# Two-layer GNN kernel: input loads and first layer norm folded into the aggregation loop, attention epilogue moved to a Vector-engine transpose, query block of 480

A Trainium2 kernel in Tile, reviewed for correctness before it was run.

## The reference

~~~python
import numpy as np
import jax
import jax.numpy as jnp
def _softmax(x, axis=-1):
    return jax.nn.softmax(x, axis=axis)
def _gelu(x):
    return jax.nn.gelu(x, approximate=True)
def _silu(x):
    return jax.nn.silu(x)
def _sigmoid(x):
    return jax.nn.sigmoid(x)
def _layernorm(x, axis=-1, eps=1e-5):
    m = jnp.mean(x, axis=axis, keepdims=True)
    v = jnp.var(x, axis=axis, keepdims=True)
    return (x - m) / jnp.sqrt(v + eps)
def _scatter_add(tgt, idx, src, axis=0):
    return tgt.at[idx].add(src)
def _segment_sum(src, seg, n):
    return jax.ops.segment_sum(src, seg, n)
kernel_name = 'mk_adj_preln_d2_adj_128_2a0b0d'
def setup_inputs(seed: int = 0):
    np.random.seed(seed)
    _w = jnp.asarray
    def _rec_inputs():
        import jax
        import jax.numpy as jnp
        _gk = jax.random.key(seed)
        x = -0.000929 + 1 * jax.random.normal(jax.random.fold_in(_gk, 1), (3327, 128), jnp.float32)
        _w = (1.0 + jnp.arange(3327, dtype=jnp.float32)) ** -0.5
        _w = _w / _w.mean()
        _pij = jnp.clip(0.00240457 * _w[:, None] * _w[None, :], 0.0, 1.0)
        _a = jax.random.uniform(jax.random.fold_in(_gk, 2), (3327, 3327)) < _pij
        _af = _a.astype(jnp.float32)
        adj = _af
        return x, adj
    x, adj = _rec_inputs()
    def _L0_gnn_setup():
        import jax, jax.numpy as jnp
        import numpy as np
        N, C_IN, C_OUT = (8192, 128, 128)
        BN_EPS = 1e-05
        EDGE_PROB = 0.004
        key = jax.random.key(seed)
        k1, k2, k3, k4, k5, k6 = jax.random.split(key, 6)
        node_features = jax.random.normal(k1, (N, C_IN), dtype=jnp.float32)
        adjacency_matrix = (jax.random.uniform(k2, (N, N)) < EDGE_PROB).astype(jnp.float32)
        s = 1.0 / np.sqrt(C_IN)
        W_n = jax.random.uniform(k3, (C_OUT, C_IN), jnp.float32, -s, s)
        b_n = jax.random.uniform(k4, (C_OUT,), jnp.float32, -s, s)
        W_c = jax.random.uniform(k5, (C_OUT, C_IN), jnp.float32, -s, s)
        b_c = jax.random.uniform(k6, (C_OUT,), jnp.float32, -s, s)
        gamma = jnp.ones((C_OUT,), jnp.float32)
        beta = jnp.zeros((C_OUT,), jnp.float32)
        return {'node_features': node_features, 'adjacency_matrix': adjacency_matrix, 'W_n': W_n, 'b_n': b_n, 'W_c': W_c, 'b_c': b_c, 'gamma': gamma, 'beta': beta}
    _L0_gnn_all = _L0_gnn_setup()
    _L0_gnn_in = {k: v for k, v in _L0_gnn_all.items() if k in ('W_n', 'b_n', 'W_c', 'b_c', 'gamma', 'beta', )}
    del _L0_gnn_all
    def _L1_gnn_setup():
        import jax, jax.numpy as jnp
        import numpy as np
        N = 1024
        D = 128
        H = 8
        key = jax.random.key(seed)
        ks = jax.random.split(key, 7)
        s = (D * H) ** (-0.5)
        return {'x': jax.random.normal(ks[0], (N, D), dtype=jnp.float32), 'spatial_encoding': jax.random.normal(ks[1], (N, N), dtype=jnp.float32), 'edge_encoding': jax.random.normal(ks[2], (N, N), dtype=jnp.float32), 'Wq': jax.random.normal(ks[3], (D * H, D), dtype=jnp.float32) * s, 'Wk': jax.random.normal(ks[4], (D * H, D), dtype=jnp.float32) * s, 'Wv': jax.random.normal(ks[5], (D * H, D), dtype=jnp.float32) * s, 'Wo': jax.random.normal(ks[6], (D, D * H), dtype=jnp.float32) * s}
    _L1_gnn_all = _L1_gnn_setup()
    _L1_gnn_in = {k: v for k, v in _L1_gnn_all.items() if k in ('Wq', 'Wk', 'Wv', 'Wo', )}
    del _L1_gnn_all
    return {
        "x": x,
        "adj": adj,
        "L0_gnn_W_n": _L0_gnn_in["W_n"],
        "L0_gnn_b_n": _L0_gnn_in["b_n"],
        "L0_gnn_W_c": _L0_gnn_in["W_c"],
        "L0_gnn_b_c": _L0_gnn_in["b_c"],
        "L0_gnn_gamma": _L0_gnn_in["gamma"],
        "L0_gnn_beta": _L0_gnn_in["beta"],
        "L1_gnn_Wq": _L1_gnn_in["Wq"],
        "L1_gnn_Wk": _L1_gnn_in["Wk"],
        "L1_gnn_Wv": _L1_gnn_in["Wv"],
        "L1_gnn_Wo": _L1_gnn_in["Wo"],
    }
def reference(x, adj, L0_gnn_W_n, L0_gnn_b_n, L0_gnn_W_c, L0_gnn_b_c, L0_gnn_gamma, L0_gnn_beta, L1_gnn_Wq, L1_gnn_Wk, L1_gnn_Wv, L1_gnn_Wo):
    import jax
    import jax.numpy as jnp
    def _L0_gnn_ref(node_features, adjacency_matrix, W_n, b_n, W_c, b_c, gamma, beta):
        import jax, jax.numpy as jnp
        import numpy as np
        N, C_IN, C_OUT = (8192, 128, 128)
        BN_EPS = 1e-05
        EDGE_PROB = 0.004
        deg = adjacency_matrix.sum(axis=1, keepdims=True)
        deg = jnp.where(deg == 0, jnp.ones_like(deg), deg)
        agg = adjacency_matrix.T @ node_features / deg
        h = agg @ W_n.T + b_n + node_features @ W_c.T + b_c
        mu = h.mean(axis=0)
        var = ((h - mu) ** 2).mean(axis=0)
        h_norm = (h - mu) * jax.lax.rsqrt(var + BN_EPS)
        return jax.nn.relu(gamma * h_norm + beta)
    def _L1_gnn_ref(x, spatial_encoding, edge_encoding, Wq, Wk, Wv, Wo):
        import jax, jax.numpy as jnp
        import numpy as np
        N = 1024
        D = 128
        H = 8
        n, d = x.shape
        h = Wq.shape[0] // d
        scale = d ** (-0.5)
        q = (x @ Wq.T).reshape(d, n, h)
        k = (x @ Wk.T).reshape(d, n, h)
        v = (x @ Wv.T).reshape(d, n, h)
        a = jnp.einsum('dnh,dmh->dnm', q, k) * scale
        a = a + spatial_encoding + edge_encoding
        a = jax.nn.softmax(a, axis=2)
        out = jnp.einsum('dnm,dmh->dnh', a, v)
        out = out.reshape(n, h * d)
        return out @ Wo.T
    h = jnp.maximum(_layernorm(x, axis=-1), 0.0)
    x = x + _L0_gnn_ref(h, adj, L0_gnn_W_n, L0_gnn_b_n, L0_gnn_W_c, L0_gnn_b_c, L0_gnn_gamma, L0_gnn_beta)
    h = jnp.maximum(_layernorm(x, axis=-1), 0.0)
    x = x + _L1_gnn_ref(h, adj, adj, L1_gnn_Wq, L1_gnn_Wk, L1_gnn_Wv, L1_gnn_Wo)
    return x
~~~

## The kernel before

This version passed the check below.

Parts that the change does not touch are left out, as marked.

~~~python
import math
from contextlib import ExitStack
import concourse.bass as bass
import concourse.tile as tile
from concourse import bass_isa, mybir
from concourse.masks import make_identity
from concourse._compat import with_exitstack
F32 = mybir.dt.float32
F32R = mybir.dt.float32r
I32 = mybir.dt.int32
AF = mybir.ActivationFunctionType
ALU = mybir.AluOpType
AX = mybir.AxisListType
PSUM = bass.MemoryType.PSUM
DRAM = bass.MemoryType.DRAM
N = 3327
D = 128
H = 8
P = 128
NC = 26
T = N * D
NP = NC * P
NB = 512
QB = 476
G = 4
EPS = 1e-5
HALF = 0.5 / math.sqrt(D)
SAFE = 30.0
SU = NC // 2
WC = 18
CH = 4 * NP // D
NG = D // G
DOUBLE = (3, 7, 11)
PARTS = (3, 5, 6, 7, 8)
def pieces(r):
    return [(p0, p1) for p0, p1 in ((0, r // 16 * 16), (r // 16 * 16, r)) if p1 > p0]
@with_exitstack
def tile_two_layer_gnn(
    ctx: ExitStack,
    tc: tile.TileContext,
    x: bass.AP,
    adj: bass.AP,
    adjT: bass.AP,
    WnT: bass.AP,
    WcT: bass.AP,
    b_n: bass.AP,
    b_c: bass.AP,
    gamma: bass.AP,
    beta: bass.AP,
    WqT: bass.AP,
    WkT: bass.AP,
    WvT: bass.AP,
    WoT: bass.AP,
    out: bass.AP,
):
    nc = tc.nc
# ... lines 57 to 59 left out
    }))
    blocks = [(n0, min(NB, N - n0)) for n0 in range(0, N, NB)]
    qblocks = [(n0, min(QB, NP - n0)) for n0 in range(0, NP, QB)]
    const = ctx.enter_context(tc.tile_pool(name="const", bufs=1))
    dram = ctx.enter_context(tc.tile_pool(name="dram", bufs=1, space=DRAM))
    TP = T + P
    qT = dram.tile([2 * H, TP], F32, name="qT")
    kT = dram.tile([2 * H, TP], F32, name="kT")
    sT = dram.tile([1, T + H], F32, name="sT")
    v1 = dram.tile([TP, H + 1], F32, name="v1")
    att = dram.tile([TP, H], F32, name="att")
    wd = dram.tile([NC - WC, P, NP], F32, name="wd")
    xd = dram.tile([NP, D], F32, name="xd")
    hd = dram.tile([P, NP], F32, name="hd")
    adjr = adjT.rearrange("(p c) n -> p c n", c=NC)
    v1b = v1[:T].rearrange("(d n) h -> d (n h)", n=N)
    attb = att[:T].rearrange("(d n) h -> d n h", n=N)
    atr = att.rearrange("(n u) h -> n (u h)", u=D)
    ident = const.tile([P, P], F32, name="ident")
    make_identity(nc, ident)
    ones = const.tile([P, P], F32, name="ones")
    nc.vector.memset(ones, 1.0)
    ov = const.tile([P, D, H + 1], F32, name="ov")
    nc.gpsimd.memset(ov, 1.0)
    zeros = const.tile([P, H], F32, name="zeros")
    nc.gpsimd.memset(zeros, 0.0)
    nc.gpsimd.dma_start(att[T:, :], zeros)
    eps = const.tile([P, 1], F32, name="eps")
    nc.vector.memset(eps, EPS)
    wqk = [const.tile([P, H * D], F32, name=n) for n in ("wq", "wk", "wv")]
    wo = const.tile([P, H, D], F32, name="wo")
    amax = const.tile([P, NC], F32, name="amax")
    norm = const.tile([1, 4], F32, name="norm")
    flag = const.tile([1, 1], I32, name="flag")
    low_half = const.tile([P, 2], F32, name="low_half")
    low = low_half[:, 0:1]
    LAG = 3
    PRE = 2
    FROM = [3 * SU] + [LAG + 1] * (NG - 1)
    qkp = ctx.enter_context(tc.tile_pool(name="qk", bufs=1))
    ksp = ctx.enter_context(tc.tile_pool(name="ks", bufs=1))
    def tile_set(x):
        q = qkp.tile([P, NP], F32R, name=f"q{x}")
        k = qkp.tile([P, NC, P], F32R, name=f"k{x}")
        v = qkp.tile([P, G, NC, H + 1], F32, name=f"v{x}")
        nc.vector.memset(v[96:, :, NC - 1, :], 0.0)
        return q, k, v
    sets = [tile_set(x) for x in range(2)]
    def q_loads(q, p0, d, n0=0, n=NP):
        qs = qT[:, bass.ds(d * N + n0, n)].rearrange("(a h) n -> a h n", h=H)
        return [
            (q[p0 + i * H : p0 + (i + 1) * H, n0 : n0 + n].bitcast(F32), qs[i // 2])
            for i in range(4)
        ]
    def k_loads(k, p0, d, n0, n):
        cols = bass.ds(d * N + n0, n)
        return [
            (k[p0 + i * 2 * H : p0 + (i + 1) * 2 * H].bitcast(F32), kT[:, cols])
            for i in range(2)
        ]
    def v_loads(v, d):
        W = NC * (H + 1)
        vd = v1b[bass.ds(d, G), :]
        vs = v.rearrange("p b c h -> p b (c h)")
        return [
            (vs[p0:p1], vd[:, p0 * W : p1 * W].rearrange("b (p w) -> p b w", w=W))
            for p0, p1 in ((0, 112), (112, P - 1))
        ] + [(
            vs[P - 1 : P, :, : W - (H + 1)],
            vd[:, (P - 1) * W :].rearrange("b (o w) -> o b w", o=1),
        )]
    def loads(tiles, d):
        q, k, v = tiles
        def dma(*args):
            return lambda: nc.sync.dma_start(*args)
        def batch(b):
            return d + b if b else d
        qs = [dma(*a) for b in range(G) for a in q_loads(q, 32 * b, batch(b))]
        vv = [dma(*a) for a in v_loads(v, d)]
        todo = []
        for half in range(2):
            ks = ksp.tile([P, NP // 2], F32R, name="ks")
            for b in range(G):
# ... lines 143 to 145 left out
                ]
            todo += vv if half == 0 else []
            todo += [qs.pop(0) for _ in range(2) if qs]
            for c in range(0, NC, 4):
                n = min(4, NC - c)
                def sort(ks=ks, c=c, n=n, half=half):
                    nc.gpsimd.tensor_copy(
# ... lines 153 to 160 left out
    def projection(wk, hj, j, s, e, quick, ov, factor):
        bank = yield
        nc.tensor.matmul(
            bank[:CH], hj, wqk[s][:, e * NB : (e + 1) * NB], start=True, stop=True
        )
        yield
        tok = slice(j * CH * D, (j + 1) * CH * D)
        if s == 2:
# ... lines 169 to 171 left out
            )
            yield
            if e:
                nc.sync.dma_start(
                    v1[tok, :].rearrange("(p u) h -> p u h", u=D), ov[:CH]
                )
            return
        o = wk.tile([P, 2, NB], F32R, name="o")
        factor = 1.0 if s else factor
        if quick:
            nc.scalar.activation(o[:CH, 0], bank[:CH], AF.Copy, scale=factor)
# ... lines 183 to 185 left out
        else:
            f = wk.tile([P, NB], F32, name="pf")
            if s:
                nc.vector.tensor_copy(f[:CH], bank[:CH])
            else:
                nc.vector.tensor_scalar(f[:CH], bank[:CH], factor, None, ALU.mult)
            nc.gpsimd.tensor_copy(o[:CH, 0], f[:CH])
            nc.gpsimd.tensor_tensor(
                o[:CH, 1], f[:CH], o[:CH, 0].bitcast(F32), ALU.subtract
            )
        yield
        for a in range(2):
            g = a * H + e * (H // 2)
            nc.sync.dma_start(
                (qT, kT)[s][g : g + H // 2, tok].rearrange("g (p u) -> p g u", u=D),
                o[:CH, a].bitcast(F32).rearrange("p (h u) -> p h u", u=D),
# ... lines 202 to 206 left out
    def outputs(wk, j):
        r = min(CH, N - j * CH)
        t = wk.tile([P, H, D], F32, name="t4")
        nc.sync.dma_start(
            t[:CH].rearrange("p e j -> p (e j)"), atr[j * CH : (j + 1) * CH, :]
        )
        xj = wk.tile([P, D], F32, name="xj")
        nc.sync.dma_start(xj[:CH], xd[j * CH : (j + 1) * CH, :])
        tT = wk.tile([P, H, P], F32, name="t4")
        def turn(e):
            bank = yield
            pt = bank.rearrange("p (i q) -> p i q", i=4)
            for i in range(4):
                nc.tensor.transpose(pt[:, i, :CH], t[:CH, 4 * e + i, :], ident[:CH, :CH])
            yield
            nc.vector.tensor_copy(tT[:, 4 * e : 4 * e + 4, :CH], pt[:, :, :CH])
            yield
        y = wk.tile([P, D], F32, name="y")
        def last(i):
            bank = yield
            for e in range(4 * i, 4 * i + 4):
                nc.tensor.matmul(
                    bank[:CH, :D], tT[:, e, :CH], wo[:, e, :],
                    start=(e == 4 * i), stop=(e == 4 * i + 3),
                )
            yield
            nc.vector.tensor_add(y[:CH], bank[:CH, :D], y[:CH] if i else xj[:CH])
            yield
            if i:
                for p0, p1 in pieces(r):
                    nc.sync.dma_start(out[j * CH + p0 : j * CH + p1, :], y[p0:p1])
        return [turn(0), turn(1), last(0), last(1)]
    def drive(part, bank=None):
        if bank is not None:
            next(part)
            part.send(bank)
        else:
            next(part, None)
    with tc.tile_pool(name="l0", bufs=1) as l0, tc.tile_pool(
        name="l0adj", bufs=3
    ) as ap, tc.tile_pool(name="l0s", bufs=2) as sp, tc.tile_pool(
        name="l0last", bufs=1
    ) as ll, tc.tile_pool(name="l0p", bufs=1, space=PSUM) as pp:
        xs = ll.tile([P, NC, D], F32, name="xs")
        A = l0.tile([P, NC, D], F32, name="A")
        B = ll.tile([P, NC, P], F32, name="B")
        C = l0.tile([P, NC, P], F32, name="C")
        A2, B2, C2 = (t.rearrange("p c d -> p (c d)") for t in (A, B, C))
        junk = l0.tile([P, N], mybir.dt.bfloat16, name="junk")
        deg = l0.tile([P, NC], F32, name="deg")
        rdeg = l0.tile([P, NC], F32, name="rdeg")
        wn = l0.tile([P, D], F32, name="wn")
        wc = l0.tile([P, D], F32, name="wc")
        cols = l0.tile([P, 4], F32, name="cols")
        bias = l0.tile([P, 1], F32, name="bias")
        acc = [pp.tile([P, NB], F32, name=f"acc{i}") for i in range(len(blocks))]
        aside = pp.tile([P, NB], F32, name="aside")
        xr = x[: (NC - 1) * P, :].rearrange("(c p) d -> p c d", p=P)
        nc.vector.memset(xs[:, NC - 1, :], 0.0)
        nc.sync.dma_start(xs[:, :4, :], xr[:, :4, :])
        for c0, c1 in ((4, 12), (12, NC - 1)):
            nc.scalar.dma_start(xs[:, c0:c1, :], xr[:, c0:c1, :])
        for p0, p1 in pieces(N - (NC - 1) * P):
            nc.scalar.dma_start(
                xs[p0:p1, NC - 1, :], x[(NC - 1) * P + p0 : (NC - 1) * P + p1, :]
            )
        root = l0.tile([P, 1], F32, name="root")
        nc.scalar.activation(root, eps, AF.Sqrt)
        for t, w in zip(wqk, (WqT, WkT, WvT)):
            nc.gpsimd.dma_start(t, w)
        nc.gpsimd.dma_start(wc, WcT)
        for i, b in enumerate((b_n, b_c, gamma, beta)):
            nc.gpsimd.dma_start(cols[:, i : i + 1], b.rearrange("o d -> d o"))
        nc.gpsimd.dma_start(wn, WnT)
        nc.gpsimd.dma_start(wo, WoT.rearrange("(e p) o -> p e o", p=P))
        st = l0.tile([P, NC, 6], F32, name="ln_st")
        mv = l0.tile([P, NC, 2], F32, name="ln_mv")
        sd = l0.tile([P, NC], F32, name="ln_sd")
        rs = l0.tile([P, NC], F32, name="ln_rs")
        mr = l0.tile([P, NC], F32, name="ln_mr")
        def stats(i, root=True):
            cs = range(4 * i, min(NC, 4 * i + 4))
            for c in cs:
                nc.vector.bn_stats(st[:, c, :], xs[:, c, :])
            for c in cs:
                nc.vector.bn_aggr(mv[:, c, :], st[:, c, :])
            if root:
                roots(4 * i, min(NC, 4 * i + 4))
        def roots(c0, c1):
            nc.scalar.activation(sd[:, c0:c1], mv[:, c0:c1, 1], AF.Sqrt, bias=eps)
        def factors(c0, c1):
            nc.vector.reciprocal(rs[:, c0:c1], sd[:, c0:c1])
            nc.vector.scalar_tensor_tensor(
                mr[:, c0:c1], mv[:, c0:c1, 0], -1.0, rs[:, c0:c1], ALU.mult, ALU.mult
            )
        def normalise(i, dst):
            factors(4 * i, min(NC, 4 * i + 4))
            for c in range(4 * i, min(NC, 4 * i + 4)):
                nc.scalar.activation(
                    dst[:, c, :], xs[:, c, :], AF.Relu,
                    bias=mr[:, c : c + 1], scale=rs[:, c : c + 1],
                )
        def turned(i, src, bank):
            n = min(4, NC - 4 * i)
            pt = bank.rearrange("p (i q) -> p i q", i=4)
            for j in range(n):
                nc.tensor.transpose(pt[:, j, :], src[:, 4 * i + j, :], ident)
            return pt[:, :n, :], slice(4 * i, 4 * i + n)
        NQ = (NC + 3) // 4
        stats(0)
        for i in range(NQ):
            if i + 1 < NQ:
                stats(i + 1)
            normalise(i, A)
        def beside(x):
            if x < NQ:
                pt, cs = turned(x, A, aside)
                nc.scalar.copy(B[:, cs, :], pt)
            elif x < 2 * NQ:
                if x == NQ:
                    nc.vector.tensor_add(bias, cols[:, 0:1], cols[:, 1:2])
                n0 = (x - NQ) * NB
                w = min(NB, NP - n0)
                nc.tensor.matmul(
                    aside[:, :w], wc, B2[:, n0 : n0 + w], start=True, stop=True
                )
                nc.scalar.activation(
                    C2[:, n0 : n0 + w], aside[:, :w], AF.Identity, bias=bias
                )
            elif x < 2 * NQ + 4:
                i = x - 2 * NQ
                sq = sp.tile([P, NB], F32, name="sq")
                w = wqk[i // 2][:, i % 2 * NB : (i % 2 + 1) * NB]
                nc.gpsimd.tensor_tensor(sq, w, w, ALU.mult)
                nc.tensor.matmul(aside[:1, :], ones[:, :1], sq, start=True, stop=True)
                nc.vector.tensor_reduce(norm[:, i : i + 1], aside[:1, :], AX.X, ALU.max)
        def spread(i):
            n = min(4, NC - 4 * i)
            cs = slice(4 * i, 4 * i + n)
            z = sp.tile([P, 4], F32, name="z")
            nc.vector.tensor_scalar(z[:, :n], deg[:, cs], 0.0, None, ALU.is_equal)
            nc.vector.tensor_add(deg[:, cs], deg[:, cs], z[:, :n])
            nc.vector.reciprocal(rdeg[:, cs], deg[:, cs])
            dg = sp.tile([P, 4, P], F32, name="dg")
            for j in range(n):
                nc.gpsimd.tensor_scalar(
                    dg[:, j, :], ident, rdeg[:, 4 * i + j : 4 * i + j + 1], None, ALU.mult
                )
            nc.tensor.matmul(
                aside[:, : n * P], ones, dg[:, :n, :].rearrange("p i q -> p (i q)"),
                start=True, stop=True,
            )
            nc.scalar.copy(B2[:, 4 * i * P : (4 * i + n) * P], aside[:, : n * P])
        for c in range(NC):
            a = ap.tile([P, 7 * NB], F32, name="a")
            nc.sync.dma_start(a[:, :N], adj[c * P : (c + 1) * P, :])
            for i, (n0, w) in enumerate(blocks):
                nc.tensor.matmul(
                    acc[i][:, :w], A[:, c, :], a[:, n0 : n0 + w],
                    start=(c == 0), stop=(c == NC - 1),
                )
            nc.scalar.activation(
                junk, a[:, :N], AF.Copy, accum_out=deg[:, c : c + 1]
            )
            nc.vector.tensor_reduce(
                amax[:, c : c + 1], a[:, :N], AX.X, ALU.max, apply_absolute_value=True
            )
            if c >= 1:
                beside(c - 1)
            i = c - 2 * NQ - 5
            if 0 <= i < NQ - 2 and 4 * i + 4 <= c:
                spread(i)
        weights = []
        for n0 in range(0, NB, NB // 2):
            a = ap.tile([P, 7 * NB], F32, name="a")
            a8 = a[:, : 8 * (NB // 2)].rearrange("p (c n) -> p c n", c=8)
            nc.sync.dma_start(a8, adjr[:, WC:, n0 : n0 + NB // 2])
            weights.append((a8, n0, NB // 2))
        def weigh_early():
            a8, n0, w = weights.pop(0)
            nc.scalar.activation(a8, a8, AF.Exp, bias=low, scale=2.0)
            nc.sync.dma_start(wd[:, :, n0 : n0 + w].rearrange("c p n -> p c n"), a8)
        top = l0.tile([P, 1], F32, name="top")
        nc.vector.tensor_reduce(top, amax, AX.X, ALU.max)
        b = l0.tile([1, 6], F32, name="bound")
        for i in range(2):
            nc.vector.tensor_tensor(
                b[:, i : i + 1], norm[:, 2 * i : 2 * i + 1], norm[:, 2 * i + 1 : 2 * i + 2],
                ALU.max,
            )
        nc.vector.tensor_tensor(b[:, 0:1], b[:, 0:1], b[:, 1:2], ALU.mult)
        nc.vector.tensor_scalar(
            b[:, 0:1], b[:, 0:1], (1.001 * D * H * HALF) ** 2, None, ALU.mult
        )
        def set_flag():
            nc.tensor.transpose(aside[:1, :P], top, ident)
            nc.vector.tensor_reduce(b[:, 1:2], aside[:1, :P], AX.X, ALU.max)
            nc.vector.tensor_scalar(b[:, 2:3], b[:, 1:2], -1.0, SAFE / 2, ALU.mult, ALU.add)
            nc.vector.tensor_tensor(b[:, 3:4], b[:, 2:3], b[:, 2:3], ALU.mult)
            nc.vector.tensor_tensor(b[:, 3:4], b[:, 0:1], b[:, 3:4], ALU.is_le)
            nc.vector.tensor_scalar(b[:, 2:3], b[:, 2:3], 0.0, None, ALU.is_ge)
            nc.vector.tensor_tensor(b[:, 2:3], b[:, 2:3], b[:, 3:4], ALU.mult)
            nc.vector.tensor_scalar(flag, b[:, 2:3], -1.0, 1.0, ALU.mult, ALU.add)
            nc.vector.tensor_scalar(b[:, 4:5], b[:, 2:3], 1e30, -1e30, ALU.mult, ALU.add)
            nc.vector.tensor_scalar(b[:, 5:6], b[:, 2:3], HALF, None, ALU.mult)
            nc.tensor.matmul(aside[:, :2], ones[:1, :P], b[:, 4:6], start=True, stop=True)
            nc.vector.tensor_copy(low_half, aside[:, :2])
        bst = l0.tile([P, NQ, 6], F32, name="bn_st")
        bmv = l0.tile([P, 2], F32, name="bn_mv")
        scale = l0.tile([P, 1], F32, name="bn_scale")
        shift = l0.tile([P, 1], F32, name="bn_shift")
# ... lines 418 to 423 left out
        for i, (n0, w) in enumerate(blocks):
            s = slice(n0, n0 + w)
            nc.vector.tensor_tensor(B2[:, s], acc[i][:, :w], B2[:, s], ALU.mult)
            nc.tensor.matmul(acc[i][:, :w], wn, B2[:, s], start=True, stop=True)
            if i >= 1:
                hidden(i - 1)
            if i in (0, 2):
                spread(NQ - 2 + i // 2)
            if i == 3:
                set_flag()
            if i in (4, 6):
                weigh_early()
        hidden(NQ - 1)
        nc.vector.bn_aggr(bmv, bst.rearrange("p i s -> p (i s)"))
        nc.scalar.activation(sd[:, :1], eps, AF.Sqrt)
        nc.scalar.activation(scale, bmv[:, 1:2], AF.Sqrt, bias=eps)
        nc.vector.reciprocal(scale, scale)
        nc.vector.tensor_mul(scale, scale, cols[:, 2:3])
        nc.vector.tensor_mul(shift, bmv[:, 0:1], scale)
# ... lines 443 to 447 left out
        def keep_nodes(cs):
            nc.sync.dma_start(
                xd.rearrange("(c p) d -> p c d", p=P)[:, cs, :], xs[:, cs, :]
            )
        def residual(i):
            pt, cs = turned(i, A, acc[i])
            nc.vector.tensor_add(xs[:, cs, :], xs[:, cs, :], pt)
            if i < 3:
                keep_nodes(cs)
        def second_norm(i, engine):
            for c in range(4 * i, min(NC, 4 * i + 4)):
                engine.tensor_scalar(
                    C[:, c, :], xs[:, c, :], rs[:, c : c + 1], mr[:, c : c + 1],
                    ALU.mult, ALU.add,
                )
        def columns(i, scalar):
            pt, cs = turned(i, C, acc[i])
            if scalar:
                nc.scalar.activation(B[:, cs, :], pt, AF.Relu)
            else:
                nc.vector.tensor_scalar(B[:, cs, :], pt, 0.0, None, ALU.max)
        def keep_columns(i0, i1):
            s = slice(4 * i0 * P, min(NC, 4 * i1) * P)
            nc.gpsimd.dma_start(hd[:, s], B2[:, s])
        def project_now(j, banks):
            todo = projections(sp, B2[:, j * CH : (j + 1) * CH], j, True, ov, low_half[:CH, 1:2])
            for p, b in zip(todo, banks):
                drive(p, b)
# ... lines 476 to 480 left out
        relu(1)
        stats(0, False)
        relu(2)
        roots(0, 4)
        residual(1)
        factors(0, 4)
        second_norm(0, nc.vector)
        columns(0, True)
        relu(3)
        stats(1, False)
        residual(2)
        project_now(0, [acc[j] for j in (6, 5, 4, 0)] + [aside, acc[1]])
        q, k, v = sets[0]
        ks = sets[1][1].rearrange("p c n -> p (c n)")
        for b in range(G):
            for args in k_loads(ks, 32 * b, b, 0, NP):
                nc.sync.dma_start(*args)
        for args in v_loads(v, 0):
            nc.sync.dma_start(*args)
        for i in range(4, NQ):
            relu(i)
        for b in range(G):
            for args in q_loads(q, 32 * b, b, 0, NB):
                nc.scalar.dma_start(*args)
        for i in range(2, NQ):
            if i > 2:
                residual(i)
            stats(i, False)
        nc.gpsimd.dma_start(
            xd.rearrange("(c p) d -> p c d", p=P)[:, 12:, :], xs[:, 12:, :]
        )
        roots(4, NC)
        factors(4, NC)
        for i in range(1, NQ):
            second_norm(i, nc.gpsimd if i % 3 == 0 else nc.vector)
        for i in range(1, NQ):
            columns(i, i % 2 == 0)
        for x, c in enumerate(range(0, NC, 4)):
            n = min(4, NC - c)
            (nc.scalar.copy if x % 2 else nc.gpsimd.tensor_copy)(
                k[:, c : c + n, :],
                ks.bitcast(F32).rearrange("g (p c) -> g c p", c=NC)[:, c : c + n, :],
            )
        keep_columns(0, NQ)
    def weigh(tiles, av, w, e, b, c, first, last):
        nc.tensor.matmul(
            av[32 * b : 32 * b + H + 1, :w], tiles[2][:, b, c, :], e,
            start=first, stop=last,
        )
    def finish(rp, av, d0, n0, w):
        J = 4
        R = -(-w // J)
        avs = rp.tile([P, QB], F32, name="avs")
        nc.vector.tensor_copy(avs[:, : R * J], av[:, : R * J])
        yield
        pt = av[:, : J * G * (H + 1)].rearrange("p (j q) -> p j q", j=J)
        some = ident.rearrange("p (b h) -> p b h", h=32)[:, :, : H + 1]
        for j in range(J):
            nc.tensor.matmul(
                pt[:R, j, :], avs[:, j : j + (R - 1) * J + 1 : J], some, start=True, stop=True
            )
            if j % 2:
                yield
        pv = pt.rearrange("p j (b h) -> p b j h", h=H + 1)
        ri = rp.tile([P, G, J], F32, name="ri")
        nc.vector.tensor_scalar(ri[:R], pv[:R, :, :, H], 1e-30, None, ALU.max)
        nc.vector.reciprocal(ri[:R], ri[:R])
        o = rp.tile([P, G, J, H], F32, name="oq")
        nc.vector.tensor_tensor(
            o[:R], pv[:R, :, :, :H], ri[:R].unsqueeze(3).to_broadcast([R, G, J, H]),
            ALU.mult,
        )
        yield
        r, j = divmod(min(w, N - n0), J)
        nc.sync.dma_start(
            attb[bass.ds(d0, G), n0 : n0 + r * J, :].rearrange(
                "b (p j) h -> p b (j h)", j=J
            ),
            o[:r].rearrange("p b j h -> p b (j h)"),
        )
        if j:
            nc.sync.dma_start(
                attb[bass.ds(d0, G), n0 + r * J : n0 + r * J + j, :].rearrange(
                    "b (o j) h -> o b (j h)", o=1
                ),
                o[r : r + 1, :, :j, :].rearrange("p b j h -> p b (j h)"),
            )
    def rows_of(c):
        return min(P, N - c * P)
    def attention():
        with tc.tile_pool(name="adj", bufs=4) as ap, tc.tile_pool(
            name="adw", bufs=3
        ) as wp, tc.tile_pool(name="wk", bufs=2) as wk, tc.tile_pool(
            name="exf", bufs=6
        ) as fp, tc.tile_pool(name="exd", bufs=4) as ep, tc.tile_pool(
            name="res", bufs=2
        ) as rp, tc.tile_pool(name="psc", bufs=3, space=PSUM) as psc, tc.tile_pool(
            name="pav", bufs=1, space=PSUM
        ) as pav:
            avs2 = [pav.tile([P, NB], F32, name=f"av{x}") for x in range(2)]
            for av in avs2:
                nc.vector.memset(av, 0.0)
            if True:
                steps = [
                    (i, y, s)
                    for i in range(NG) for y in range(len(qblocks)) for s in range(SU)
                ]
                def at(i):
                    return i * G
# ... lines 590 to 592 left out
                for s in range(SU):
                    j, k = (sum(len(x[i]) for x in kinds) for i in range(2))
                    n = 2 if s in DOUBLE else 1
                    kinds.append((
                        [(x // 2, x % 2) for x in range(j, j + 4 - n)],
# ... lines 598 to 600 left out
                for x, (i, y, s) in enumerate(steps):
                    n0, w = qblocks[y]
                    for c, _ in pairs(s)[0]:
                        if (0, i, y, c // 2) not in have:
                            have[0, i, y, c // 2] = None
                            wanted.append((x, 0, i, y, c // 2))
                    for c, _ in pairs(s)[1]:
                        if (1, i, y, c) not in have:
                            have[1, i, y, c] = None
                            wanted.append((x, 1, i, y, c))
                def fetch(x):
                    while wanted and wanted[0][0] <= x:
                        _, kind, i, y, c = wanted.pop(0)
                        n0, w = qblocks[y]
                        if kind:
                            a = wp.tile([P, QB], F32, name="wt")
                            nc.sync.dma_start(a[:, :w], wd[c - WC, :, n0 : n0 + w])
                        else:
                            a = ap.tile([P, 2, QB], F32, name="at")
                            n = min(2, WC - 2 * c)
                            nc.sync.dma_start(
                                a[:, :n, :w], adjr[:, 2 * c : 2 * c + n, n0 : n0 + w]
                            )
                        have[kind, i, y, c] = a
                def product(i, y, c, half):
# ... lines 626 to 628 left out
                    p = psc.tile([P, 2, NB], F32, name="s")
                    for x in range(2):
                        rs = slice(64 * half + 32 * x, 64 * half + 32 * x + 32)
                        nc.tensor.matmul(
                            p[:, x, :we], k[rs, c, :], q[rs, n0 : n0 + we],
                            start=True, stop=True,
                        )
                    return p
# ... lines 637 to 640 left out
                ]
                late = None
                def more_weights(i, y, s):
                    k, phase = divmod(s, 3)
                    if i or y + 1 >= len(qblocks):
                        return
                    n0, w = qblocks[y + 1]
                    c = WC + 2 * k
                    if phase == 0 and k:
                        nc.sync.dma_start(
                            wd[c - 2 - WC : c - WC, :, n0 : n0 + w].rearrange("c p n -> p c n"),
                            have["w"][:, :, :w],
# ... lines 653 to 655 left out
                    if phase == 0:
                        have["w"] = wk.tile([P, 2, QB], F32, name="t4")
                        nc.sync.dma_start(
                            have["w"][:, :, :w], adjr[:, c : c + 2, n0 : n0 + w]
                        )
# ... lines 661 to 668 left out
                def go_on(i, y, s):
# ... lines 670 to 673 left out
                    for j in [1, 2] if i == 0 else [i + 2] if i + 2 < NG else []:
                        if (y, s) != (2 * (j - 1) if i == 0 else 0, 3):
                            continue
                        hj = wk.tile([P, CH], F32, name="hj")
                        nc.sync.dma_start(hj, hd[:, j * CH : (j + 1) * CH])
                        extra.extend(projections(wk, hj, j, False, ov, low_half[:CH, 1:2]))
                    if (y, s) == (2, 12) and i:
                        extra.extend(outputs(wk, i - 1))
                def second(part):
# ... lines 683 to 685 left out
                    n0, w = qblocks[y]
                    av = avs2[(i * len(qblocks) + y) % 2]
                    ps = sum(pairs(s), [])
                    for j in (0, 1) if part == 0 else (2, 3):
                        c, half = ps[j]
                        for x in range(2):
                            weigh(
                                sets[i % 2], av, w, es[j][:, x, :w], 2 * half + x, c,
                                s == 0 and part == 0, s == SU - 1 and part == 1,
                            )
                    if part:
                        waiting.pop(0)
                        if s == SU - 1:
                            ending.append(finish(rp, av, at(i), qblocks[y][0], w))
                def step():
                    for g in ending[:1]:
                        if next(g, g) is g:
                            ending.pop(0)
                def first(x):
                    i, y, s = steps[x]
                    return product(i, y, *pairs(s)[1][0])
                coming = None
                for x, (i, y, s) in enumerate(steps):
                    n0, w = qblocks[y]
# ... lines 710 to 717 left out
                    if x > 1:
                        for args in others[:2]:
                            nc.sync.dma_start(*args)
                        del others[:2]
                    due = len(waiting) == LAG
                    plain, rest = pairs(s)
                    d = ep.tile([P, 3, 2, QB], F32, name="d")
                    es = [d[:, j] for j in range(len(plain))]
                    def add(j, p):
                        c = plain[j][0]
                        nc.vector.scalar_tensor_tensor(
                            d[:, j, :, :w],
                            have[0, i, y, c // 2][:, c % 2, :w]
                            .unsqueeze(1).to_broadcast([P, 2, w]),
                            SAFE / 2, p[:, :, :w], ALU.min, ALU.add,
                        )
                    def weighted(c, p):
                        f = fp.tile([P, 2, QB], F32, name="f")
# ... lines 736 to 738 left out
                        nc.gpsimd.tensor_tensor(
                            f[:, :, :w], f[:, :, :w],
                            have[1, i, y, c][:, :w].unsqueeze(1).to_broadcast([P, 2, w]),
                            ALU.mult,
                        )
# ... lines 744 to 782 left out
    def attention_shifted():
        with tc.tile_pool(name="shq", bufs=1) as shp, tc.tile_pool(
            name="adjs", bufs=2
        ) as ap, tc.tile_pool(name="exs", bufs=4) as ep, tc.tile_pool(
            name="ress", bufs=2
        ) as rp, tc.tile_pool(name="pscs", bufs=3, space=PSUM) as psc, tc.tile_pool(
            name="pavs", bufs=1, space=PSUM
        ) as pav:
            avs2 = [pav.tile([P, NB], F32, name=f"avs{x}") for x in range(2)]
# ... lines 792 to 795 left out
            with tc.For_i(0, D, G) as d0:
                for start in loads(tiles, d0):
                    start()
                sh = shp.tile([P, N], F32, name="sh")
# ... lines 800 to 804 left out
                for y, (n0, w) in enumerate(qblocks):
# ... lines 806 to 813 left out
                    for c in range(NC):
                        if c % 2 == 0:
                            a = ap.tile([P, 2, NB], F32, name="ats")
                            nc.sync.dma_start(a[:, :, :w], adjr[:, c : c + 2, n0 : n0 + w])
                        e = ep.tile([P, G, NB], F32, name="e")
# ... lines 819 to 821 left out
                        for b0 in range(0, G, 2):
                            s = psc.tile([P, 2, NB], F32, name="ss")
# ... lines 824 to 850 left out
    def general():
        with tc.tile_pool(name="gw", bufs=2) as wk, tc.tile_pool(name="gv", bufs=1) as gv, tc.tile_pool(
            name="gp", bufs=1, space=PSUM
        ) as gp:
            banks = [gp.tile([P, NB], F32, name=f"g{i}") for i in range(6)]
            ov = gv.tile([P, D, H + 1], F32, name="gov")
            nc.gpsimd.memset(ov, 1.0)
            for j in range(NG):
                hj = wk.tile([P, CH], F32, name="hj")
# ... lines 860 to 864 left out
        with tc.tile_pool(name="sh", bufs=1) as sh, tc.tile_pool(
            name="shw", bufs=2
        ) as shw, tc.tile_pool(name="shp", bufs=2, space=PSUM) as shp, tc.tile_pool(
            name="sht", bufs=1, space=PSUM
        ) as sht:
            with tc.For_i(0, D, 1) as d:
                q8 = sh.tile([4 * H, NP], F32R, name="q8")
                k8 = sh.tile([4 * H, NP], F32R, name="k8")
                for args in q_loads(q8, 0, d) + k_loads(k8, 0, d, 0, NP):
                    nc.sync.dma_start(*args)
                big = sh.tile([P, NC, 4], F32, name="big")
                nc.vector.memset(big, 0.0)
                for c in range(NC):
                    r = rows_of(c)
                    a = shw.tile([P, N], F32, name="sa")
                    nc.sync.dma_start(a[:r], adj[c * P : c * P + r, :])
                    for i, m0 in enumerate(range(0, N, 2 * NB)):
                        w = min(2 * NB, N - m0)
                        p = shp.tile([P, 2 * NB], F32, name="sp")
# ... lines 884 to 898 left out
                most = sh.tile([P, NC], F32, name="most")
                nc.vector.tensor_reduce(most, big, AX.X, ALU.max)
                pt = sht.tile([NC, P], F32, name="st")
                nc.tensor.transpose(pt, most, ident)
                shift = sh.tile([NC, P], F32, name="shift")
# ... lines 904 to 915 left out
        with tc.tile_pool(name="gw2", bufs=2) as wk, tc.tile_pool(
            name="gp2", bufs=1, space=PSUM
        ) as gp:
            banks = [gp.tile([P, NB], F32, name=f"h{i}") for i in range(4)]
# ... lines 920 to 928 left out
def kernel(**inputs):
# ... lines 930 to 955 left out
    args = [
        nc.dram_tensor(n, v.shape, mybir.dt.from_np(v.dtype), kind="ExternalInput").ap()
        for n, v in arrays.items()
    ]
    out = nc.dram_tensor("out", (N, D), F32, kind="ExternalOutput").ap()
# ... lines 961 to 965 left out
~~~

## The change

The change starts the adjacency stream earlier. It puts the `x` loads on the sync queue between adjacency chunks and computes the first layer norm four chunks at a time inside the aggregation loop, instead of all at once before it. The attention epilogue drops its PE matmuls against the identity and uses one 32×32-block Vector transpose per query block. For that, `QB` becomes 480, a multiple of 32, and the epilogue shrinks to three stages, with `PARTS` cut to match.

~~~diff
--- before.py
+++ after.py
@@ -20,9 +20,9 @@
 NC = 26
 T = N * D
 NP = NC * P
 NB = 512
-QB = 476
+QB = 480
 G = 4
 EPS = 1e-5
 HALF = 0.5 / math.sqrt(D)
 SAFE = 30.0
@@ -30,9 +30,9 @@
 WC = 18
 CH = 4 * NP // D
 NG = D // G
 DOUBLE = (3, 7, 11)
-PARTS = (3, 5, 6, 7, 8)
+PARTS = (3, 7, 8)
 def pieces(r):
     return [(p0, p1) for p0, p1 in ((0, r // 16 * 16), (r // 16 * 16, r)) if p1 > p0]
 @with_exitstack
 def tile_two_layer_gnn(
@@ -263,14 +263,17 @@
         aside = pp.tile([P, NB], F32, name="aside")
         xr = x[: (NC - 1) * P, :].rearrange("(c p) d -> p c d", p=P)
         nc.vector.memset(xs[:, NC - 1, :], 0.0)
         nc.sync.dma_start(xs[:, :4, :], xr[:, :4, :])
-        for c0, c1 in ((4, 12), (12, NC - 1)):
-            nc.scalar.dma_start(xs[:, c0:c1, :], xr[:, c0:c1, :])
-        for p0, p1 in pieces(N - (NC - 1) * P):
-            nc.scalar.dma_start(
-                xs[p0:p1, NC - 1, :], x[(NC - 1) * P + p0 : (NC - 1) * P + p1, :]
-            )
+        def load_x(c):
+            if c < 2:
+                c0, c1 = ((4, 12), (12, NC - 1))[c]
+                nc.sync.dma_start(xs[:, c0:c1, :], xr[:, c0:c1, :])
+            if c == 1:
+                for p0, p1 in pieces(N - (NC - 1) * P):
+                    nc.sync.dma_start(
+                        xs[p0:p1, NC - 1, :], x[(NC - 1) * P + p0 : (NC - 1) * P + p1, :]
+                    )
         root = l0.tile([P, 1], F32, name="root")
         nc.scalar.activation(root, eps, AF.Sqrt)
         for t, w in zip(wqk, (WqT, WkT, WvT)):
             nc.gpsimd.dma_start(t, w)
@@ -312,13 +315,8 @@
             for j in range(n):
                 nc.tensor.transpose(pt[:, j, :], src[:, 4 * i + j, :], ident)
             return pt[:, :n, :], slice(4 * i, 4 * i + n)
         NQ = (NC + 3) // 4
-        stats(0)
-        for i in range(NQ):
-            if i + 1 < NQ:
-                stats(i + 1)
-            normalise(i, A)
         def beside(x):
             if x < NQ:
                 pt, cs = turned(x, A, aside)
                 nc.scalar.copy(B[:, cs, :], pt)
@@ -359,8 +357,16 @@
             nc.scalar.copy(B2[:, 4 * i * P : (4 * i + n) * P], aside[:, : n * P])
         for c in range(NC):
             a = ap.tile([P, 7 * NB], F32, name="a")
             nc.sync.dma_start(a[:, :N], adj[c * P : (c + 1) * P, :])
+            load_x(c)
+            if c % 4 == 0:
+                i = c // 4
+                if c == 0:
+                    stats(i)
+                normalise(i, A)
+                if i + 1 < NQ:
+                    stats(i + 1)
             for i, (n0, w) in enumerate(blocks):
                 nc.tensor.matmul(
                     acc[i][:, :w], A[:, c, :], a[:, n0 : n0 + w],
                     start=(c == 0), stop=(c == NC - 1),
@@ -527,45 +533,33 @@
             av[32 * b : 32 * b + H + 1, :w], tiles[2][:, b, c, :], e,
             start=first, stop=last,
         )
     def finish(rp, av, d0, n0, w):
-        J = 4
-        R = -(-w // J)
-        avs = rp.tile([P, QB], F32, name="avs")
-        nc.vector.tensor_copy(avs[:, : R * J], av[:, : R * J])
+        J = -(-w // 32)
+        avs = rp.tile([P, QB // 32, 32], F32, name="avs")
+        nc.vector.transpose(
+            avs[:, :J, :].rearrange("p j h -> p (j h)"),
+            av[:, : 32 * J].rearrange("p (q j) -> p j q", j=J),
+        )
         yield
-        pt = av[:, : J * G * (H + 1)].rearrange("p (j q) -> p j q", j=J)
-        some = ident.rearrange("p (b h) -> p b h", h=32)[:, :, : H + 1]
-        for j in range(J):
-            nc.tensor.matmul(
-                pt[:R, j, :], avs[:, j : j + (R - 1) * J + 1 : J], some, start=True, stop=True
-            )
-            if j % 2:
-                yield
-        pv = pt.rearrange("p j (b h) -> p b j h", h=H + 1)
-        ri = rp.tile([P, G, J], F32, name="ri")
-        nc.vector.tensor_scalar(ri[:R], pv[:R, :, :, H], 1e-30, None, ALU.max)
-        nc.vector.reciprocal(ri[:R], ri[:R])
-        o = rp.tile([P, G, J, H], F32, name="oq")
+        ri = rp.tile([P, QB // 32], F32, name="ri")
+        nc.vector.tensor_scalar(ri[:, :J], avs[:, :J, H], 1e-30, None, ALU.max)
+        nc.vector.reciprocal(ri[:, :J], ri[:, :J])
+        o = rp.tile([P, QB // 32, H], F32, name="oq")
         nc.vector.tensor_tensor(
-            o[:R], pv[:R, :, :, :H], ri[:R].unsqueeze(3).to_broadcast([R, G, J, H]),
+            o[:, :J, :], avs[:, :J, :H], ri[:, :J].unsqueeze(2).to_broadcast([P, J, H]),
             ALU.mult,
         )
         yield
-        r, j = divmod(min(w, N - n0), J)
-        nc.sync.dma_start(
-            attb[bass.ds(d0, G), n0 : n0 + r * J, :].rearrange(
-                "b (p j) h -> p b (j h)", j=J
-            ),
-            o[:r].rearrange("p b j h -> p b (j h)"),
-        )
-        if j:
-            nc.sync.dma_start(
-                attb[bass.ds(d0, G), n0 + r * J : n0 + r * J + j, :].rearrange(
-                    "b (o j) h -> o b (j h)", o=1
-                ),
-                o[r : r + 1, :, :j, :].rearrange("p b j h -> p b (j h)"),
-            )
+        r = 32 - (n0 + 32 * J > N)
+        for b in range(G):
+            ab = att[bass.ds((d0 + b if b else d0) * N + n0, 32 * J), :].rearrange(
+                "(q j) h -> q (j h)", j=J
+            )
+            ob = o[32 * b : 32 * b + 32, :J, :].rearrange("q j h -> q (j h)")
+            nc.sync.dma_start(ab[:r], ob[:r])
+            if r < 32:
+                nc.sync.dma_start(ab[r:, : (J - 1) * H], ob[r:, : (J - 1) * H])
     def rows_of(c):
         return min(P, N - c * P)
     def attention():
         with tc.tile_pool(name="adj", bufs=4) as ap, tc.tile_pool(
~~~

## The check

The check is the build for the chip, then a run in the instruction-level simulator with its race detector on. The run must end, and the outputs must be finite and agree with the reference within bounds. The ways it can end:

A. it passes
B. a data race: two accesses to the same memory (SBUF, PSUM or DRAM) that nothing orders, a PSUM bank conflict among them
C. a semaphore race: a wait that different increments can meet, or an increment or clear that is not ordered with a wait and can change what the wait sees
D. deadlock or hang: instructions wait on each other for ever, whether the build finds the cycle, the simulator stops, or the run times out
E. NaN or inf turns up in an output or on the way
F. wrong values: finite, but they differ from the reference by more than the check allows
G. a read of memory that was never written or still holds another tile's data, or an access out of bounds
H. the build refuses the kernel: no space, an operand or instruction that the hardware rules do not allow, or a check of the builder such as low-precision accumulation
I. the chip stops the program with an error

## The review, before the run

**First-layer loop, tile `A` (least trusted).** Before the change, every `normalise(i, A)` ran ahead of the loop. Now group `i` (chunks 4i to 4i+3) is written only at `c == 4 * i`.

`A` has two readers in the loop:
- The aggregation matmul reads `A[:, c, :]`, which is group `c // 4`. That group is written at or before this trip, so this reader is safe.
- The call `if c >= 1: beside(c - 1)` is unchanged. For `x < NQ` it runs `turned(x, A, aside)`, which transposes all of group `x` on trip `c = x + 1`.

| trip c | `beside` reads | chunks | written at |
|---|---|---|---|
| 1 | group 0 | 0–3 | c = 0 |
| 2 | group 1 | 4–7 | c = 4 |
| 3 | group 2 | 8–11 | c = 8 |
| 7 | group 6 | 24–25 | c = 24 |

From trip 2 on, the transposes precede the write in program order. Tile derives dependencies from that order, so `normalise(1, A)` becomes a write after the read and waits for the transposes. Reordering cannot repair it.

`A` already has its slot from group 0, so nothing stops the read at slot allocation. `l0` is opened before any earlier pool has been released, so chunks 4–7 are fresh bytes that the simulator fills with NaN.

The value is not harmless. `nc.scalar.copy(B[:, cs, :], pt)` puts it in `B`. The `wc` matmul carries it to `C2`, then batch norm takes statistics over all nodes. No line recomputes `B` from the finished `A` before `C2` uses it. Either the read itself is reported or NaN shows just after it.

**`x` loads.** `load_x(0)` brings chunks 4–11 and `load_x(1)` brings 12–25. `stats(1)` at c=0 and `stats(2)` at c=4 need only chunks 4–11. `stats(3)` at c=8 comes after both loads. The memset of chunk 25 precedes its partial load. Safe.

**`finish`, layout.** 3328 = 6·480 + 448, so in `attention` J is 15 or 14 and 32·J equals `w` exactly. The Trainium skill's page "VectorE: DVE Perf Modes" says the Vector transpose works in 32×32 blocks. With input `p (q j) -> p j q`, this gives `avs[32b+q, j, h] = av[32b+h, q*J+j]`. That matches the store view `(q j) h -> q (j h)`. Rows 9–31 of each band are covered by the memset of `av`. The output is passed 2-D and the input 3-D; element counts agree, but a builder shape check remains a small risk.

**`finish`, tail.** For n0 = 2880 and J = 14, `r` is 31. The stores cover 31·14 + 13 = 447 rows, which is 3327 − 2880. The view reaches one row past `N`, inside the `P` rows of padding for the last `d`, and that row is not stored.

**`PARTS`.** The new generator needs three `next` calls: two yields and the end. `PARTS` has three entries. The two `av` banks alternate, and the epilogue ends at step 8 of the following block. `outputs` at `(2, 12)` needs at most about 124 rows of the next batch, all in block 0, whose store is issued by (1, 8). Safe.

**Query block.** The early `wd` and `q` loads cover 512 columns, at least 480. A score half of 480 fp32 fits a 2 KiB bank. The attention pools grow by roughly 640 bytes per partition. The visible tiles total about 208,200 bytes against about 212,990 usable, going by the size table on the Trainium skill's page "SBUF — State Buffer". It is tight but fits.

**Semaphores and deadlock.** All synchronisation is generated by Tile. `ap` keeps three buffers. Each adjacency chunk's readers depend only on loads already issued on the sync queue, so no cycle appears.

**Numerics.** The reciprocal still has its 1e-30 floor. The epilogue moves data without rounding.

Chances: A 3%, B 2%, C 1%, D 2%, E 32%, F 3%, G 51%, H 5%, I 1%.

Forecast: G

## The result

The version produced NaN or inf.

~~~text
NonfiniteError: aside_139 has 65536 nan elements, 100%
~~~

## The repair

A later version passed the same check. Against the failing version:

~~~diff
--- before.py
+++ after.py
@@ -353,25 +353,24 @@
             nc.tensor.matmul(
                 aside[:, : n * P], ones, dg[:, :n, :].rearrange("p i q -> p (i q)"),
                 start=True, stop=True,
             )
             nc.scalar.copy(B2[:, 4 * i * P : (4 * i + n) * P], aside[:, : n * P])
         for c in range(NC):
             a = ap.tile([P, 7 * NB], F32, name="a")
             nc.sync.dma_start(a[:, :N], adj[c * P : (c + 1) * P, :])
             load_x(c)
-            if c % 4 == 0:
-                i = c // 4
+            if c < NQ:
                 if c == 0:
-                    stats(i)
-                normalise(i, A)
-                if i + 1 < NQ:
-                    stats(i + 1)
+                    stats(c)
+                normalise(c, A)
+                if c + 1 < NQ:
+                    stats(c + 1)
             for i, (n0, w) in enumerate(blocks):
                 nc.tensor.matmul(
                     acc[i][:, :w], A[:, c, :], a[:, n0 : n0 + w],
                     start=(c == 0), stop=(c == NC - 1),
                 )
             nc.scalar.activation(
                 junk, a[:, :N], AF.Copy, accum_out=deg[:, c : c + 1]
             )
             nc.vector.tensor_reduce(
~~~

## Why

**The fault.** The change moved the first layer norm into the aggregation loop under `if c % 4 == 0:` with `i = c // 4` and `normalise(i, A)`. Group i, which is chunks 4i to 4i+3 of `A`, is therefore written on trip c = 4i: group 1 on trip 4, group 2 on trip 8, group 6 on trip 24.

The call `if c >= 1: beside(c - 1)` was left as it was. For `x < NQ`, `beside(x)` runs `turned(x, A, aside)`, so it transposes group x on trip x + 1. That schedule needs one new group per trip, and the new loop supplied one group every four trips.

**Order of events.**
- Trip 0 writes group 0, and trip 1 transposes it. This is correct.
- Trip 2 transposes group 1, chunks 4 to 7. Its writer, `normalise(1, A)`, comes two trips later in the code.
- Dependencies follow code order, so the transposes have no producer to wait for. The later write waits for them instead.
- `A` got its slot at the write of group 0, so the bytes belong to `A`. No earlier SBUF pool had been released, so nothing had written them and the simulator's NaN fill is still there.
- Here the read is not refused. It delivers NaN.

**The message.** `aside` is `[P, NB]`, which is 128 × 512 = 65536 elements. Group 1 has four chunks, and four transposes of 128 columns fill all 512 columns. This fits "aside_139 has 65536 nan elements, 100%". The finite values that group 0 left in the bank on trip 1 are all overwritten. `nc.scalar.copy(B[:, cs, :], pt)` then reads the bank.

Groups 2 to 6 are also read before they are written, on trips 3 to 7 against trips 8 to 24. The aggregation matmul is not at fault: `A[:, c, :]` lies in group c // 4, which is written on trip 4·(c // 4), at or before c.

**The repair.** It replaces the condition by `if c < NQ:` and calls `normalise(c, A)`. Group x is now written on trip x and transposed on trip x + 1. The aggregation matmul stays safe because c // 4 is never greater than c, and all seven groups are written by trip 6.

The `stats(c)` and `stats(c + 1)` lines keep the statistics in step with the new pace. The loads keep up too. Trip 1 needs chunks 8 to 11 for `stats(2)`, loaded by `load_x(0)`. Trip 2 needs chunks 12 to 15 for `stats(3)`, loaded by `load_x(1)`.

This is a cure: the transposes now read written data, and no check was loosened. The whole repair is this one block. `QB = 480`, `PARTS = (3, 7, 8)`, the new `finish` and `load_x` are the same in the version that passed, so none of them caused the failure.

**Not settled.** The message names a tile and not an instruction. The NaN may have been noticed after the fourth transpose of trip 2 or at the copy that reads the bank. The `wc` matmul on trip 9 would also fill the bank with NaN, but only after NaN had already gone through `aside` and `B`. The cause is the same in every case.

## On a chip

It would do harm: the transposes would read whatever bytes SBUF held in chunks 4 to 25 of `A`, and `B` and then `C2` would be wrong for all nodes after the first 512, with nothing in the code to raise an error. This rests on the order of the code; what those bytes would hold on a chip is not shown.

## The review in hindsight

The review found the cause exactly. Its table sets trip 2 of `beside` against the write of group 1 at c = 4, and it rightly saw that Tile turns the later write into one that waits for the read.

It chose the wrong letter, G at 51% against E at 32%. The step that went wrong is "Either the read itself is reported or NaN shows just after it." That left the two open and then favoured the report without checking which applied.

The review's own facts were right: "`A` already has its slot from group 0" and the chunks are "fresh bytes that the simulator fills with NaN". Here the bytes that the tile owns and nobody has written were not refused when the transposes read them. The read succeeded here and handed on NaN, so the first visible failure is a non-finite value in `aside`.

Its safe findings on `finish`, `PARTS`, the query block and the loads agree with the repaired version, which keeps those lines and passed.

## What to carry to other kernels

When a producer moves from before a loop into it, list every reader in that loop with the trip on which it reads each part, and compare that with the trip of the write. Two readers can consume one tile at different paces: here the matmul took one chunk per trip and the transposes took four. Tile orders accesses as the code lists them, so a read placed before its write is not repaired by scheduling. In the simulator, an `nc.tensor.transpose` of an unwritten part of a tile that already has its slot, in bytes that no earlier tile has used, can deliver NaN and not be refused at the read, as here.
